# A change to a kernel

A Trainium2 kernel in raw Bass. Each change is traced through the code before it is run; then its result is given, and at the end why.

## The inputs

From the reference program:

~~~python
kernel_name = 'mk_audio_tower_d1_tok_audfeat512_r4_9cf363'
~~~

The reference program's inputs, by name, type and shape:

~~~text
x: float32 [64, 750, 2]
L0_tok_W: float32 [256, 128]
L0_tok_b: float32 [128]
L0_tok_gamma: float32 [128]
L0_tok_beta: float32 [128]
L0_attn_in_proj_w: float32 [384, 128]
L0_attn_in_proj_b: float32 [384]
L0_attn_out_proj_w: float32 [128, 128]
L0_attn_out_proj_b: float32 [128]
L0_attn_t: float32 [8]
L0_ffn_router_w: float32 [16, 128]
L0_ffn_gate_w: float32 [16, 128, 256]
L0_ffn_up_w: float32 [16, 128, 256]
L0_ffn_down_w: float32 [16, 256, 128]
~~~

## The kernel

This version passes the check below. Parts that the changes do not touch are left out, as marked.

~~~python
from contextlib import ExitStack
import numpy as np
import concourse.bass as bass
from concourse import mybir
F32 = mybir.dt.float32
U32 = mybir.dt.uint32
I32 = mybir.dt.int32
ALU = mybir.AluOpType
ACT = mybir.ActivationFunctionType
AX_X = mybir.AxisListType.X
P = 128
B = 64
S = 10
T = S // 2
D = 128
H = 8
DH = D // H
E = 16
F = 256
TOPK = 2
TOK = B * S
CHUNKS = S + 1
WROW = 2 * F + F
MAXB = TOK // P
NOV = (TOK * TOPK - E) // P
BLK = E + 1
ROWS = E * TOK
ROW = D + 3
TAIL = 4
NBUF = 4
FILL = 10
EPS_TOK = 1e-3
EPS_LN = 1e-5
FAR = -1e30
C_ID = 0
C_TRI = C_ID + P
C_ONE = C_TRI + P
# ... lines 38 to 44 stand in the diff
C_BLK = C_THR + MAXB - 1
C_DST = C_BLK + NOV
C_TOK = C_DST + TOPK * T
C_WQKV = C_TOK + T
C_WOUT = C_WQKV + 3 * D
C_WROUTE = C_WOUT + D
C_BQKV = C_WROUTE + E
C_END = C_BQKV + 3
def constants():
# ... lines 54 to 56 left out
    c[:, C_TRI:C_TRI + P] = p[:, None] < p[None, :]
    c[:, C_ONE:C_ONE + P] = 1.0
    c[:, C_HEAD + (S - 1) * H:C_HEAD + S * H] = (p[:, None] // DH == np.arange(H)[None, :]) * DH ** -0.5
    c[:, C_IOTA:C_IOTA + E] = np.arange(E)
# ... lines 61 to 63 left out
    c[0:2, C_DIST:C_DIST + T * S] = (-(q - np.arange(S)[None, None, :]) ** 2.0).reshape(2, T * S)
    c[:, C_HALF:C_HALF + T] = -0.5
    c[:, C_THR:C_THR + MAXB - 1] = P * np.arange(1, MAXB)
    c[:, C_BLK:C_BLK + NOV] = np.arange(NOV)
    dst = TOPK * np.arange(T)[None, :] + np.arange(TOPK)[:, None]
    c[:, C_DST:C_TOK] = dst.reshape(1, -1) + TOPK * T * p[:, None]
    c[:, C_TOK:C_WQKV] = P * np.arange(T)[None, :] + p[:, None]
    return c
def audio_tower(nc, first, rows_d, gb, t_head, table, toks, expert_w, out):
    with ExitStack() as ctx:
        def sb(name, shape, dt=F32):
            return ctx.enter_context(nc.sbuf_tensor(name, shape, dt))
        def sem(name):
            return ctx.enter_context(nc.semaphore(name))
        ps = ctx.enter_context(nc.psum_tensor("ps", [P, 8, 512], F32))
# ... lines 79 to 85 stand in the diff
        headT = sb("headT", [2, H])
        cst = sb("cst", [P, C_END])
        expW = sb("expW", [P, E * WROW])
        stats = sb("stats", [P, T, 6])
        mv = sb("mv", [P, T, 2])
# ... lines 91 to 102 stand in the diff
        bias = sb("bias", [2, T, S * H])
# ... lines 104 to 132 stand in the diff
        novi = sb("novi", [1, E])
        eom = sb("eom", [1, NOV, E])
        eov = sb("eov", [1, NOV, E])
# ... lines 136 to 156 left out
        disp = nc.dram_tensor("disp", [ROWS, ROW], F32).ap()
# ... lines 158 to 168 left out
        s_filled = sem("s_filled")
# ... lines 170 to 179 left out
        qk_ps = sem("qk_ps")
        k_ready = sem("k_ready")
        q_ready = sem("q_ready")
        v_ps = sem("v_ps")
        v_ready = sem("v_ready")
        bias_ready = sem("bias_ready")
        prod_first = sem("prod_first")
        prod_ready = sem("prod_ready")
        sT_ps = sem("sT_ps")
        sT_ready = sem("sT_ready")
        scores_ps = sem("scores_ps")
# ... lines 191 to 212 stand in the diff
        ctl_ready = sem("ctl_ready")
        s_disp = sem("s_disp")
        xs_in = [sem(f"xs_in{u}") for u in range(NBUF)]
# ... lines 216 to 233 left out
        yb_in = [sem(f"yb_in{n}") for n in range(2)]
        fin_ready = sem("fin_ready")
        s_out = sem("s_out")
# ... lines 237 to 267 stand in the diff
        def stream_ps(t):
            return ps[:, SCORES[t], 3 * P:3 * P + D]
        OVER_ROWS = 3
        def combined(t):
            return ps[:, (1, 5)[t // 4], (t % 4) * D:(t % 4 + 1) * D]
        block = ctx.enter_context(nc.Block())
        @block.sync
        def _(sp):
# ... lines 276 to 279 left out
            sp.dma_start(disp.rearrange("(p n r) c -> p n (r c)", p=P, r=FILL),
                         blank[:, :, :].rearrange("p r c -> p (r c)").unsqueeze(1)
                         .broadcast_to([P, ROWS // P // FILL, FILL * ROW])).then_inc(s_filled, 16)
# ... lines 283 to 287 left out
            sp.dma_start(ybuf.rearrange("(p n) c -> p n c", p=P),
                         zeros[:, :].unsqueeze(1).broadcast_to([P, TOPK * T, D])).then_inc(y_clear, 16)
            sp.wait_ge(s_disp, 16 * T * TOPK)
            for u in range(NBUF):
                sp.dma_start(xs[:, u, :], disp[u * TOK:u * TOK + P, :]).then_inc(xs_in[u], 16)
            with sp.Fori(1, E // NBUF) as g:
                for u in range(NBUF):
                    row = sp.snap((g * NBUF + u) * TOK)
                    sp.wait_ge(xs_used, g * NBUF + (u - NBUF + 1))
                    sp.dma_start(xs[:, u, :], disp[bass.ds(row, P), :]).then_inc(xs_in[u], 16)
            sp.wait_ge(ctl_ready, 1)
            n_over = sp.value_load(ctl[0:1, 0:1], min_val=0, max_val=NOV)
            row = sp.value_load(ctl[0:1, 1 + NOV:2 + NOV], min_val=0, max_val=ROWS // P - 1) * P
            sp.wait_ge(xs_used, E - NBUF + 1)
            sp.dma_start(xs[:, 0, :], disp[bass.ds(row, P), :]).then_inc(xs_in[0], 16)
# ... lines 303 to 307 left out
            with sp.If(n_over > 1):
                with sp.Fori(1, NOV) as i:
                    with sp.If(i < n_over):
                        row = sp.snap(sp.value_load(ctl[0:1, bass.ds(i + (1 + NOV), 1)],
                                                    min_val=0, max_val=ROWS // P - 1) * P)
                        sp.wait_ge(comb_ps, i + (TAIL - 1))
                        sp.dma_start(xs[:, 0, :], disp[bass.ds(row, P), :]).then_inc(xs_over, 16)
            sp.wait_ge(fin_ready, 1)
            sp.dma_start(out.rearrange("b (t r) d -> r b t d", r=2)[0], fin[0:B, :, :]).then_inc(s_out, 16)
            sp.wait_ge(s_out, 16 * 2)
        @block.gpsimd
        def _(pool):
            nc.gpsimd.memset(blank[:, :, :], 0.0).then_inc(s_blank, 1)
            pool.wait_ge(s_blank, 1)
            nc.gpsimd.memset(blank[:, :, D:ROW], float(4 * TOPK * TOK)).then_inc(s_blank, 1)
            pool.wait_ge(in_table, 16)
            def power(n, a, b):
                pool.wait_ge(var_ready, n)
                nc.gpsimd.tensor_tensor(rstd[:, a:b], mve[:, a:b], cst[:, C_HALF + a:C_HALF + b],
                                        ALU.pow).then_inc(rstd_ready, 1)
            for n in range(4):
                power(1 + n, *HALVES[n % 2])
            pool.wait_ge(in_ln, 16)
            pool.wait_ge(h_ready, 2)
            nc.gpsimd.tensor_tensor(hb[:, :, :], h[:, :, :], gbo[:, 2, :].unsqueeze(1).broadcast_to([P, T, D]),
# ... lines 333 to 373 stand in the diff
                    in_=ys[:, u, :], in_offset=None, bounds_check=TOPK * TOK - 1,
                    oob_is_err=False).then_inc(done, 16)
            pool.wait_ge(y_clear, 16)
            with pool.Fori(0, SENT_Y // NBUF) as g:
                for u in range(NBUF):
                    pool.wait_ge(y_ready, g * NBUF + (u + 1))
                    pool.sem_inc(y_taken, 1)
# ... lines 381 to 385 left out
        def _(act):
            act.wait_ge(tokB_clear, 1)
            act.dma_start(tokB[0:1, :], rows_d).then_inc(in_rows, 16)
# ... lines 389 to 444 stand in the diff
                nc.scalar.copy(xsT[:, b, :], ps[:, bank, 0:P]).then_inc(xsT_ready, 1)
                nc.scalar.copy(meta[:, bass.ds(e, 1), :].rearrange("p a c -> p (a c)"),
                               xs[:, src, D:ROW]).then_inc(xs_used, 1)
# ... lines 448 to 450 left out
            def take_result(b, n, e):
                act.wait_ge(y_ps, e + 1)
                nc.scalar.copy(yt[:, n, :], ps[:, RESULT[b], 0:D]).then_inc(yt_ready, 1)
# ... lines 454 to 476 left out
            act.dma_start(out.rearrange("b (t r) d -> r b t d", r=2)[1], fin[B:P, :, :]).then_inc(s_out, 16)
        @block.vector
        def _(dve):
            count = [0]
            def mark(ins):
                count[0] += 1
                ins.then_inc(dv, 1)
                return count[0]
            def need(step):
# ... lines 486 to 491 stand in the diff
            def centre(n, a, b):
                for t in range(a, b):
                    dve.wait_ge(proj_ps, t + 1)
                    got = mark(nc.vector.bn_stats(stats[:, t, :], ps[:, t, 0:D]))
                    if t > a:
                        need(aggregated)
                        mark(nc.vector.scalar_tensor_tensor(pg[:, t - 1, :], ps[:, t - 1, 0:D], mv[:, t - 1, 0:1],
                                                            gbo[:, 0, :], ALU.subtract, ALU.mult))
                    need(got)
                    aggregated = mark(nc.vector.bn_aggr(mv[:, t, :], stats[:, t, :]))
                need(aggregated)
                nc.vector.tensor_scalar(mve[:, a:b], mv[:, a:b, 1], EPS_TOK, None, ALU.add).then_inc(var_ready, 1)
                return mark(nc.vector.scalar_tensor_tensor(pg[:, b - 1, :], ps[:, b - 1, 0:D], mv[:, b - 1, 0:1],
                                                           gbo[:, 0, :], ALU.subtract, ALU.mult))
            def scale(n, a, b, centred):
# ... lines 507 to 512 left out
                nc.vector.sem_inc(h_ready, 1)
# ... lines 514 to 519 left out
                nc.vector.tensor_scalar(mve[:, a:b], mv[:, a:b, 1], EPS_LN, None, ALU.add).then_inc(var_ready, 1)
            def normal(n, a, b):
                dve.wait_ge(rstd_ready, n)
                for t in range(a, b):
                    nc.vector.tensor_scalar(xn[:, t, :], h[:, t, :], mv[:, t, 0:1], rstd[:, t:t + 1],
                                            ALU.subtract, ALU.mult).then_inc(xn_ready, 1)
# ... lines 526 to 536 left out
            need(mark(nc.vector.tensor_tensor(sig[:, 0, :], headT[:, :], headT[:, :], ALU.mult)))
            need(mark(nc.vector.scalar_tensor_tensor(sig[:, 1, :], sig[:, 0, :], 2.0, sig[:, 0, :],
                                                     ALU.mult, ALU.mult)))
            need(mark(nc.vector.tensor_scalar(sig[:, 2, :], sig[:, 1, :], 1e-37, None, ALU.max)))
            need(mark(nc.vector.reciprocal(sig[:, 3, :], sig[:, 2, :])))
            dve.wait_ge(in_table, 16)
            need(mark(nc.vector.tensor_tensor(
                bias[:, :, :].rearrange("r t (k h) -> r (t k) h", h=H),
                cst[0:2, C_DIST:C_DIST + T * S].unsqueeze(2).broadcast_to([2, T * S, H]),
                sig[:, 3, :].unsqueeze(1).broadcast_to([2, T * S, H]), ALU.mult)))
            nc.vector.tensor_scalar(bias[:, :, :], bias[:, :, :], FAR, None, ALU.max).then_inc(bias_ready, 1)
# ... lines 548 to 652 stand in the diff
            need(mark(nc.vector.tensor_tensor(ovm[:, :, :], chosen[:, :].unsqueeze(2).broadcast_to([1, E, MAXB - 1]),
                                              cst[0:1, C_THR:C_BLK].unsqueeze(1).broadcast_to([1, E, MAXB - 1]),
                                              ALU.is_gt)))
            need(mark(nc.vector.tensor_reduce(nov[:, :], ovm[:, :, :], AX_X, ALU.add)))
            need(mark(nc.vector.tensor_tensor_scan(novi[:, :], cst[0:1, C_ONE:C_ONE + E], nov[:, :], 0.0,
                                                   ALU.mult, ALU.add)))
            mark(nc.vector.tensor_copy(ctl[0:1, 0:1], novi[0:1, E - 1:E]))
            need(mark(nc.vector.tensor_tensor(
                eom[:, :, :], novi[0:1, :].unsqueeze(1).broadcast_to([1, NOV, E]),
                cst[0:1, C_BLK:C_BLK + NOV].unsqueeze(2).broadcast_to([1, NOV, E]), ALU.is_le)))
            mark(nc.vector.tensor_tensor(eov[:, :, :], eom[:, :, :], nov[0:1, :].unsqueeze(1)
                                         .broadcast_to([1, NOV, E]), ALU.mult))
            need(mark(nc.vector.tensor_reduce(eof[:, :], eom[:, :, :], AX_X, ALU.add)))
            mark(nc.vector.tensor_reduce(eob[:, :], eov[:, :, :], AX_X, ALU.add))
            need(mark(nc.vector.tensor_scalar(eof2[:, :], eof[:, :], float(E - 1), None, ALU.min)))
# ... lines 668 to 673 left out
            nc.vector.sem_inc(ctl_ready, 1)
            def gated(b, e):
                dve.wait_ge(sg_ready, e + 1)
                nc.vector.tensor_tensor(hid[:, b % 2, :], sg[:, b, :], ps[:, GATE[b], F:2 * F],
                                        ALU.mult).then_inc(hid_ready, 1)
# ... lines 679 to 682 left out
            def result(b, u, e):
                dve.wait_ge(y_ps, e + 1)
                nc.vector.tensor_copy(yi[:, u:u + 1], meta[:, bass.ds(e, 1), 0:1].rearrange("p a c -> p (a c)"))
                nc.vector.tensor_scalar(ys[:, u, :], ps[:, RESULT[b], 0:D],
                                        meta[:, bass.ds(e, 1), 1:2].rearrange("p a c -> p (a c)"), None,
                                        ALU.mult).then_inc(y_ready, 1)
# ... lines 689 to 694 left out
            def spread(n, e):
# ... lines 696 to 698 left out
                nc.vector.tensor_scalar(comb[:, n, :], iota[:, :], m[:, 2:3], m[:, 1:2],
                                        ALU.is_equal, ALU.mult).then_inc(comb_ready, 1)
# ... lines 701 to 715 left out
            dve.wait_ge(h2_ready, T)
# ... lines 717 to 730 left out
            need(summed)
            nc.vector.tensor_tensor(fin[:, 0:4, :], acc[:, 0:4, :],
                                    ps[:, 1, :].rearrange("p (t d) -> p t d", t=4), ALU.add)
            nc.vector.tensor_tensor(fin[:, 4, :], acc[:, 4, :], combined(4), ALU.add).then_inc(fin_ready, 1)
        @block.tensor
        def _(pe):
            mm = nc.tensor.matmul
            def keep_clock(n, bank=IDLE):
                for _ in range(n):
                    mm(ps[:, bank, 0:P], zeros[:, :], zeros[:, :], start=True, stop=True)
            pe.wait_ge(zeros_set, 1)
            keep_clock(8)
            pe.wait_ge(in_rows, 16)
# ... lines 744 to 755 stand in the diff
                nc.tensor.transpose(ps[:, t, P:2 * P], xn[:, t, :], ident).then_inc(xnT_ps, 1)
            def values(k):
                return mm(ps[:, VALUES + k // 4, (k % 4) * D:(k % 4 + 1) * D],
                          xnT[:, k, :, :].rearrange("p r b -> p (r b)"),
# ... lines 760 to 769 stand in the diff
            def scores(i, first=0, end=S):
                o = ps[0:S * H, SCORES[i], P:2 * P]
# ... lines 772 to 785 stand in the diff
                if end == S:
                    last.then_inc(sT_ps, 1)
            def scores_T(i):
# ... lines 789 to 866 stand in the diff
                nc.tensor.transpose(ps[:, bank, 0:P], xs[:, src, 0:D], ident).then_inc(xsT_ps, 1)
            def gate_up(b, e, w):
                pe.wait_ge(xsT_ready, e + 1)
                mm(ps[:, GATE[b], :], xsT[:, b, :], expW[:, bass.ds(w * WROW, 2 * F)],
                   start=True, stop=True).then_inc(g_ps, 1)
            def hidden_T(b, e):
                pe.wait_ge(hid_ready, e + 2)
                for c in range(2):
                    last = nc.tensor.transpose(ps[:, HID_T, c * P:(c + 1) * P],
                                               hid[:, b, c * P:(c + 1) * P], ident)
                last.then_inc(hidT_ps, 1)
            def down(b, e, w):
                pe.wait_ge(hidT_ready, e + 1)
                for c in range(2):
                    last = mm(ps[:, RESULT[b], 0:D], hidT[:, b, c, :],
                              expW[:, bass.ds(w * WROW + (2 * F + c * D), D)], start=(c == 0), stop=(c == 1))
                last.then_inc(y_ps, 1)
            def combine(n, made, first=False):
                pe.wait_ge(yt_ready, made)
                pe.wait_ge(comb_ready, made)
                for t in range(T):
                    last = mm(combined(t), comb[:, n, t * P:(t + 1) * P], yt[:, n, :], start=first and t % 4 == 0,
                              stop=True, skip_group_check=True)
                last.then_inc(comb_ps, 1)
# ... lines 891 to 934 left out
_ARGS = ["first", "rows", "gb", "t_head", "table", "toks", "expert_w"]
def kernel(x, L0_tok_W, L0_tok_b, L0_tok_gamma, L0_tok_beta, L0_attn_in_proj_w, L0_attn_in_proj_b,
           L0_attn_out_proj_w, L0_attn_out_proj_b, L0_attn_t, L0_ffn_router_w, L0_ffn_gate_w,
           L0_ffn_up_w, L0_ffn_down_w):
    import numpy as _np
# ... lines 940 to 942 left out
    a = _np.ascontiguousarray
    xf = _np.asarray(x).reshape(B, -1)[:, :CHUNKS * P]
    ex = [a(_np.asarray(L0_ffn_gate_w).transpose(1, 0, 2)),
          a(_np.asarray(L0_ffn_up_w).transpose(1, 0, 2)),
          a(_np.asarray(L0_ffn_down_w).reshape(E, 2, P, D).transpose(2, 0, 1, 3).reshape(P, E, 2 * D))]
    inb = _np.asarray(L0_attn_in_proj_b)
    x_t = xf.reshape(B, CHUNKS, P).transpose(2, 1, 0).reshape(P, CHUNKS * B)
# ... lines 950 to 956 stand in the diff
                                  _np.asarray(L0_ffn_router_w).T, inb.reshape(3, D).T], axis=1),
        "toks": _np.arange(TOK, dtype=_np.float32),
        "expert_w": _np.concatenate(ex, axis=2).reshape(P, E * WROW),
# ... lines 960 to 966 left out
    out = nc.dram_tensor("out_dram", (B, S, D), _mybir.dt.float32, kind="ExternalOutput").ap()
# ... lines 968 to 970 left out
~~~

## The check

Each version is built for the chip and then run in the instruction-level simulator with its race detector on. The run must end, and the outputs must be finite and agree with the reference within bounds. A version can fail by a data race, a semaphore race, a deadlock, NaN or inf, wrong values, a read of memory that it has not written, or a refusal by the build. The simulator fills memory that was never written with NaN and refuses most reads of bytes that still belong to an earlier tile. The race detector takes semaphore waits and drains, with what follows from them, as order. Queue order serves between TensorE's matmuls and transposes, except in the row-tile case below; on another engine it does not order a compute instruction's write after an earlier compute instruction's read, whatever the distance. It also counts as data races, when nothing orders them, two engines on one PSUM bank and 32-partition quadrant, reads included; two matmuls from different row tiles of one tiling mode into one bank and quadrant; and two Pool instructions in which different Q7 cores both read or both write the same 16 partitions, the cores being counted from each operand's start partition. A wait on an engine's compute instruction covers its earlier compute instructions. Most reads of SBUF or PSUM bytes last written under another tensor's name are refused, padding included.

## Change 1, to the kernel above

~~~diff
--- before.py
+++ after.py
@@ -38,7 +38,7 @@
 C_HEAD = C_ONE + P
 C_IOTA = C_HEAD + (2 * S - 1) * H
 C_EBASE = C_IOTA + E
-C_PAR = C_EBASE + E
+C_PAR = C_EBASE + TOPK * E
 C_DIST = C_PAR + P
 C_HALF = C_DIST + T * S
 C_THR = C_HALF + T
@@ -79,7 +79,7 @@
         xw = sb("xw", [P, CHUNKS * B + 2 * D])
         xT = xw[:, 0:CHUNKS * B]
         tokW = xw[:, CHUNKS * B:].rearrange("p (c d) -> p c d", c=2)
-        tokB = sb("tokB", [P, D])
+        tokB = sb("tokB", [P, 2 * D])
         ones = sb("ones", [P, P])
         zeros = sb("zeros", [P, P])
         gbo = sb("gbo", [P, 3, D])
@@ -91,12 +91,15 @@
         mve = sb("mve", [P, T])
         rstd = sb("rstd", [P, T])
         nmr = sb("nmr", [P, T])
+        lnv = sb("lnv", [P, T])
+        negm = sb("negm", [P, T])
+        eps = sb("eps", [P, 1])
         pg = sb("pg", [P, T, D])
         h = sb("h", [P, T, D])
         hb = sb("hb", [P, T, D])
         xn = sb("xn", [P, T, D])
         xnT = sb("xnT", [P, S, 2, B])
-        qT = sb("qT", [P, TOK])
+        qT = sb("qT", [P, P])
         kT = sb("kT", [P, TOK])
         actw = sb("actw", [1, 1])
         sig = sb("sig", [2, 4, H])
@@ -104,29 +107,23 @@
         prod = sb("prod", [P, T, S * P])
         sT = sb("sT", [S * H, T, P])
         mx = sb("mx", [P, 2, H])
-        sc = sb("sc", [P, 2, S * H])
-        ex = sb("ex", [P, 2, S * H])
         den = sb("den", [P, 2, H])
         rden = sb("rden", [P, 2, H])
         pn = sb("pn", [P, 2, S * H])
         v = sb("v", [P, S * D])
-        prodv = sb("prodv", [P, 2, S * D])
-        osum = sb("osum", [P, 2, D])
+        prodv = sb("prodv", [P, 3, S * D])
         oT = sb("oT", [P, T, P])
         h2 = sb("h2", [P, T, D])
         pay = sb("pay", [P, TOPK, T, ROW])
         x2T = sb("x2T", [P, T, P])
         top = sb("top", [P, T, 8])
         topi = sb("topi", [P, T, 8], U32)
-        idxf = sb("idxf", [P, T, TOPK])
         oh = sb("oh", [P, T, TOPK, E])
-        mask = sb("mask", [P, T, E])
-        cum = sb("cum", [P, T, E])
+        cum = sb("cum", [P, T, TOPK, E])
         chosen = sb("chosen", [1, E])
         ed = sb("ed", [P, T])
         ed1 = sb("ed1", [P, T])
-        spick = sb("spick", [P, T, TOPK, E])
-        slotf = sb("slotf", [P, T, TOPK])
+        spick = sb("spick", [P, T, TOPK, TOPK, E])
         slot = sb("slot", [P, T, TOPK], U32)
         ovm = sb("ovm", [1, E, MAXB - 1])
         nov = sb("nov", [1, E])
@@ -191,22 +188,23 @@
         sub_ready = sem("sub_ready")
         exp_ready = sem("exp_ready")
         pn_ready = sem("pn_ready")
+        wv_ready = sem("wv_ready")
         pv_ready = sem("pv_ready")
-        osum_ready = sem("osum_ready")
         o_ps = sem("o_ps")
         oT_ready = sem("oT_ready")
         a_ps = sem("a_ps")
-        pl = sem("pl")
+        al = sem("al")
         stats_ready = sem("stats_ready")
-        nmr_ready = sem("nmr_ready")
         x2_ready = sem("x2_ready")
         h2_ready = sem("h2_ready")
         x2T_ps = sem("x2T_ps")
         x2T_ready = sem("x2T_ready")
         lg_ps = sem("lg_ps")
         top_ready = sem("top_ready")
+        ed_made = sem("ed_made")
         ed_ready = sem("ed_ready")
-        mask_ready = sem("mask_ready")
+        oh_ready = sem("oh_ready")
+        cum_ready = sem("cum_ready")
         rank_ps = sem("rank_ps")
         cnt_ps = sem("cnt_ps")
         slot_ready = sem("slot_ready")
@@ -237,31 +235,32 @@
         ident = cst[:, C_ID:C_ID + P]
         outW = cst[:, C_WOUT:C_WOUT + D]
         routeW = cst[:, C_WROUTE:C_WROUTE + E]
-        SCORES = (0, 4, 5, 6, 7)
+        KEYS, VALUES, QUERIES = 0, 2, 6
+        SCORES = (5, 0, 4, 3, 6)
         HEADS, ROUTE = 1, 2
-        VALUES = 5
-        IDLE = 7
-        FREED = 3
-        SENT = (0, 1, 2, 4, 8, TOPK * T)
-        EARLY = 2
+        IDLE = 5
+        FREED = 7
+        ON_POOL = (0, 2)
         GATE, ROWS_T, HID_T, RESULT = (0, 1, 3, 4), 5, 6, (7, 2)
         FIRST_ROWS = (5, 6, 7)
         HALVES = ((0, 3), (3, T))
         SENT_Y = BLK - TAIL
-        def products(engine, i, a=0, b=S):
+        def products(engine, i, query, a=0, b=S):
             return engine.tensor_tensor(
                 prod[:, i, a * P:b * P].rearrange("p (k r b) -> p k r b", k=b - a, r=2),
-                qT[:, i * P:(i + 1) * P].rearrange("p (r b) -> p r b", r=2).unsqueeze(1)
-                .broadcast_to([P, b - a, 2, B]),
+                query.rearrange("p (r b) -> p r b", r=2).unsqueeze(1).broadcast_to([P, b - a, 2, B]),
                 kT[:, a * B:b * B].rearrange("p (k b) -> p k b", k=b - a).unsqueeze(2)
                 .broadcast_to([P, b - a, 2, B]), ALU.mult)
         def filled(t):
-            return cst[:, C_EBASE:C_EBASE + E] if t == 0 else cum[:, t - 1, :]
-        def weighted_values(engine, i):
+            return (cst[:, C_EBASE:C_EBASE + TOPK * E].rearrange("p (j e) -> p j e", j=TOPK) if t == 0
+                    else cum[:, t - 1, :, :])
+        def weights_of(i):
+            return ps[:, SCORES[i], 0:S * H]
+        def weighted_values(engine, i, weights):
             return engine.tensor_tensor(
-                prodv[:, i % 2, :].rearrange("p (n d) -> p n d", d=DH),
+                prodv[:, i % 3, :].rearrange("p (n d) -> p n d", d=DH),
                 v[:, :].rearrange("p (n d) -> p n d", d=DH),
-                pn[:, i % 2, :].unsqueeze(2).broadcast_to([P, S * H, DH]), ALU.mult)
+                weights.unsqueeze(2).broadcast_to([P, S * H, DH]), ALU.mult)
         def twice(t):
             return (xnT[:, 2 * t:2 * t + 2, :, :],
                     ps[:, t, P:2 * P].rearrange("p (r b) -> p r b", r=2).unsqueeze(2).broadcast_to([P, 2, 2, B]))
@@ -333,41 +332,18 @@
                                     ALU.add).then_inc(hb_ready, 1)
             pool.wait_ge(k_ready, 1)
             pool.wait_ge(q_ready, 1)
-            for i in range(EARLY, T):
-                products(nc.gpsimd, i).then_inc(prod_ready, 1)
-            def weigh(i):
-                pool.wait_ge(v_ready, 1)
-                pool.wait_ge(pn_ready, i + 1)
-                weighted_values(nc.gpsimd, i).then_inc(pv_ready, 1)
-            def dispatch(t, j):
-                if t == 0 and j == 0:
-                    pool.wait_ge(s_filled, 16)
+            products(nc.gpsimd, T - 1, qT[:, :]).then_inc(prod_ready, 1)
+            pool.wait_ge(v_ready, 1)
+            for n, i in enumerate(ON_POOL):
+                pool.wait_ge(pn_ready, n + 1)
+                weighted_values(nc.gpsimd, i, pn[:, n, :]).then_inc(pv_ready, 1)
+            pool.wait_ge(s_filled, 16)
+            for t in range(T):
                 pool.wait_ge(slot_ready, t + 1)
-                pool.wait_ge(x2_ready, TOPK * t + j + 1)
-                nc.gpsimd.indirect_dma_start(
-                    out=disp, out_offset=bass.IndirectOffsetOnAxis(ap=slot[:, t, j:j + 1], axis=0),
-                    in_=pay[:, j, t, :], in_offset=None).then_inc(s_disp, 16)
-            def scale_and_shift(t):
-                pool.wait_ge(stats_ready, t + 1)
-                nc.gpsimd.tensor_scalar(mve[:, t:t + 1], mv[:, t, 1:2], EPS_LN, None, ALU.add).then_inc(pl, 1)
-                pool.wait_ge(pl, 3 * t + 1)
-                nc.gpsimd.tensor_tensor(rstd[:, t:t + 1], mve[:, t:t + 1], cst[:, C_HALF + t:C_HALF + t + 1],
-                                        ALU.pow).then_inc(pl, 1)
-                pool.wait_ge(pl, 3 * t + 2)
-                nc.gpsimd.tensor_scalar(nmr[:, t:t + 1], mv[:, t, 0:1], rstd[:, t:t + 1], -1.0,
-                                        ALU.mult, ALU.mult).then_inc(pl, 1)
-                pool.wait_ge(pl, 3 * t + 3)
-                pool.sem_inc(nmr_ready, 1)
-            weigh(1)
-            sent = 0
-            for j in range(T + 1):
-                if j < T:
-                    scale_and_shift(j)
-                if j + 2 < T:
-                    weigh(j + 2)
-                for n in range(sent, SENT[j]):
-                    dispatch(n // TOPK, n % TOPK)
-                sent = SENT[j]
+                for j in range(TOPK):
+                    nc.gpsimd.indirect_dma_start(
+                        out=disp, out_offset=bass.IndirectOffsetOnAxis(ap=slot[:, t, j:j + 1], axis=0),
+                        in_=pay[:, j, t, :], in_offset=None).then_inc(s_disp, 16)
             def scatter(u, done):
                 nc.gpsimd.indirect_dma_start(
                     out=ybuf, out_offset=bass.IndirectOffsetOnAxis(ap=yi[:, u:u + 1], axis=0),
@@ -389,56 +365,79 @@
             act.dma_start(gbo[:, :, :].rearrange("p a d -> p (a d)"), gb.partition_broadcast(P)).then_inc(in_ln, 16)
             act.dma_start(cst[:, :], table).then_inc(in_table, 16)
             act.wait_ge(ones_set, 1)
+            nc.scalar.preload_act_table_set("natural_log_exp_and_others")
             nc.scalar.activation(actw[:, :], ones[0:1, 0:1], ACT.Exp)
             act.wait_ge(in_table, 16)
             for t in range(0, T, 2):
                 act.wait_ge(xnT_ps, t + 1)
                 nc.scalar.copy(*twice(t)).then_inc(xnT_even, 1)
             act.wait_ge(qk_ps, 1)
-            nc.scalar.activation(kT[:, :], ps[:, 0:2, :].rearrange("p a b -> p (a b)")[:, 0:TOK],
+            nc.scalar.activation(kT[:, :], ps[:, KEYS:KEYS + 2, :].rearrange("p a b -> p (a b)")[:, 0:TOK],
                                  ACT.Identity, bias=cst[:, C_BQKV + 1:C_BQKV + 2]).then_inc(k_ready, 1)
+            act.wait_ge(qk_ps, 2)
+            nc.scalar.copy(qT[:, :], ps[:, QUERIES + 1, 0:P]).then_inc(q_ready, 1)
             act.wait_ge(v_ps, 1)
             nc.scalar.copy(v[:, :], ps[:, VALUES:VALUES + 3, :].rearrange("p a b -> p (a b)")[:, 0:S * D]
                            ).then_inc(v_ready, 1)
-            def exponent(i):
-                act.wait_ge(sub_ready, i + 1)
-                nc.scalar.activation(ex[:, i % 2, :], sc[:, i % 2, :], ACT.Exp).then_inc(exp_ready, 1)
             def take_scores(i):
                 act.wait_ge(sT_ps, i + 1)
                 nc.scalar.copy(sT[:, i, :], ps[0:S * H, SCORES[i], P:2 * P]).then_inc(sT_ready, 1)
-            def normalised(t, n):
-                act.wait_ge(nmr_ready, t + 1)
-                nc.scalar.activation(pay[:, n, t, 0:D], stream_ps(t), ACT.Identity,
+            def exponent(i):
+                act.wait_ge(sub_ready, i + 1)
+                nc.scalar.activation(weights_of(i), weights_of(i), ACT.Exp).then_inc(exp_ready, 1)
+            def take_heads(i):
+                act.wait_ge(o_ps, i + 1)
+                nc.scalar.activation(oT[:, i, :], ps[:, HEADS, (i % 2) * P:(i % 2 + 1) * P], ACT.Identity,
+                                     bias=cst[:, C_BQKV + 2:C_BQKV + 3]).then_inc(oT_ready, 1)
+            def normalised(t):
+                act.wait_ge(stats_ready, t + 1)
+                nc.scalar.activation(lnv[:, t:t + 1], mv[:, t, 1:2], ACT.Ln, bias=eps[:, :]).then_inc(al, 1)
+                nc.scalar.activation(negm[:, t:t + 1], mv[:, t, 0:1], ACT.Copy, scale=-1.0)
+                act.wait_ge(al, 3 * t + 1)
+                nc.scalar.activation(rstd[:, t:t + 1], lnv[:, t:t + 1], ACT.Exp, scale=-0.5).then_inc(al, 1)
+                act.wait_ge(al, 3 * t + 2)
+                nc.scalar.activation(nmr[:, t:t + 1], negm[:, t:t + 1], ACT.Copy,
+                                     scale=rstd[:, t:t + 1]).then_inc(al, 1)
+                act.wait_ge(al, 3 * t + 3)
+                nc.scalar.activation(pay[:, 0, t, 0:D], stream_ps(t), ACT.Identity,
                                      bias=nmr[:, t:t + 1], scale=rstd[:, t:t + 1]).then_inc(x2_ready, 1)
-            for i in range(2):
+            def take_normal(t):
+                act.wait_ge(x2T_ps, t + 1)
+                nc.scalar.copy(x2T[:, t, :], ps[:, ROUTE, 0:P]).then_inc(x2T_ready, 1)
+            def odds(t):
+                act.wait_ge(top_ready, t + 1)
+                nc.scalar.activation(ed[:, t:t + 1], top[:, t, 0:1], ACT.Exp, bias=top[:, t, 1:2],
+                                     scale=-1.0).then_inc(ed_made, 1)
+                act.wait_ge(ed_made, t + 1)
+                nc.scalar.activation(ed1[:, t:t + 1], ed[:, t:t + 1], ACT.Identity,
+                                     bias=ones[:, 0:1]).then_inc(ed_ready, 1)
+            for i in range(3):
                 take_scores(i)
                 exponent(i)
-            take_scores(2)
-            for j in range(T + 1):
-                t = j - 1
-                if j >= 1:
-                    normalised(t, 0)
-                    nc.scalar.copy(h2[:, t, :], stream_ps(t)).then_inc(h2_ready, 1)
-                if j == 2:
-                    exponent(4)
-                if j < T:
-                    act.wait_ge(o_ps, j + 1)
-                    nc.scalar.activation(oT[:, j, :], ps[:, HEADS, 0:P], ACT.Identity,
-                                         bias=cst[:, C_BQKV + 2:C_BQKV + 3]).then_inc(oT_ready, 1)
-                if j == 1:
-                    exponent(3)
-                if j >= 1:
-                    act.wait_ge(x2T_ps, t + 1)
-                    nc.scalar.copy(x2T[:, t, :], ps[:, ROUTE, 0:P]).then_inc(x2T_ready, 1)
-                    normalised(t, 1)
-                if j == 0:
-                    exponent(2)
-                if j + 3 < T:
-                    take_scores(j + 3)
-                if j >= 1:
-                    act.wait_ge(top_ready, t + 1)
-                    nc.scalar.activation(ed[:, t:t + 1], top[:, t, 0:1], ACT.Exp, bias=top[:, t, 1:2],
-                                         scale=-1.0).then_inc(ed_ready, 1)
+            take_heads(0)
+            take_scores(3)
+            take_heads(1)
+            exponent(3)
+            normalised(0)
+            take_normal(0)
+            take_scores(4)
+            take_heads(2)
+            odds(0)
+            exponent(4)
+            normalised(1)
+            take_normal(1)
+            take_heads(3)
+            odds(1)
+            normalised(2)
+            take_heads(4)
+            take_normal(2)
+            odds(2)
+            for t in range(3, T):
+                normalised(t)
+                take_normal(t)
+                odds(t)
+            for t in range(T):
+                nc.scalar.copy(h2[:, t, :], stream_ps(t)).then_inc(h2_ready, 1)
             nc.scalar.activation(actw[:, :], ones[0:1, 0:1], ACT.Silu)
             def take_rows(b, src, e, bank=ROWS_T):
                 act.wait_ge(xsT_ps, e + 1)
@@ -486,6 +485,7 @@
                 dve.wait_ge(dv, step)
             nc.vector.memset(tokB[:, :], 0.0).then_inc(tokB_clear, 1)
             nc.vector.memset(zeros[:, :], 0.0).then_inc(zeros_set, 1)
+            nc.vector.memset(eps[:, :], EPS_LN)
             nc.vector.memset(ones[:, :], 1.0).then_inc(ones_set, 1)
             nc.vector.memset(ctl[:, :], 0).then_inc(hid_ready, 1)
             dve.wait_ge(in_ln, 16)
@@ -548,105 +548,96 @@
             nc.vector.tensor_copy(pay[:, :, :, D], cst[:, C_DST:C_TOK].rearrange("p (j t) -> p j t", j=TOPK))
             nc.vector.tensor_copy(pay[:, :, :, D + 2], cst[:, C_TOK:C_WQKV].unsqueeze(1).broadcast_to([P, TOPK, T]))
             dve.wait_ge(qk_ps, 2)
-            nc.vector.tensor_scalar(qT[:, :], ps[:, 2:4, :].rearrange("p a b -> p (a b)")[:, 0:TOK],
-                                    cst[:, C_BQKV:C_BQKV + 1], None, ALU.add).then_inc(q_ready, 1)
             dve.wait_ge(k_ready, 1)
-            dve.wait_ge(q_ready, 1)
-            for i in range(EARLY):
-                for a in range(0, S, S // 2):
-                    products(nc.vector, i, a, a + S // 2).then_inc(prod_first, 1)
+            def multiply(i, a, b):
+                products(nc.vector, i, ps[:, QUERIES, i * P:(i + 1) * P], a, b).then_inc(prod_first, 1)
             def minus_max(i):
                 b = i % 2
                 dve.wait_ge(scores_ps, i + 1)
-                s = ps[:, SCORES[i], 0:S * H].rearrange("p (k h) -> p k h", h=H)
+                s = weights_of(i).rearrange("p (k h) -> p k h", h=H)
                 need(mark(nc.vector.tensor_reduce(mx[:, b, :], s.rearrange("p k h -> p h k"), AX_X, ALU.max)))
-                nc.vector.tensor_tensor(
-                    sc[:, b, :].rearrange("p (k h) -> p k h", h=H), s,
-                    mx[:, b, :].unsqueeze(1).broadcast_to([P, S, H]), ALU.subtract).then_inc(sub_ready, 1)
+                nc.vector.tensor_tensor(s, s, mx[:, b, :].unsqueeze(1).broadcast_to([P, S, H]),
+                                        ALU.subtract).then_inc(sub_ready, 1)
+            def softmax(i):
+                b = i % 2
+                dve.wait_ge(exp_ready, i + 1)
+                s = weights_of(i).rearrange("p (k h) -> p k h", h=H)
+                need(mark(nc.vector.tensor_reduce(den[:, b, :], s.rearrange("p k h -> p h k"), AX_X, ALU.add)))
+                need(mark(nc.vector.reciprocal(rden[:, b, :], den[:, b, :])))
+                inverse = rden[:, b, :].unsqueeze(1).broadcast_to([P, S, H])
+                if i in ON_POOL:
+                    nc.vector.tensor_tensor(pn[:, ON_POOL.index(i), :].rearrange("p (k h) -> p k h", h=H), s, inverse,
+                                            ALU.mult).then_inc(pn_ready, 1)
+                else:
+                    need(mark(nc.vector.tensor_tensor(s, s, inverse, ALU.mult)))
+            def weigh(i):
+                dve.wait_ge(v_ready, 1)
+                if i >= 3:
+                    dve.wait_ge(o_ps, i - 2)
+                weighted_values(nc.vector, i, weights_of(i)).then_inc(wv_ready, 1)
             def stream_stats(t):
                 dve.wait_ge(a_ps, t + 1)
                 need(mark(nc.vector.bn_stats(stats[:, t, :], stream_ps(t))))
                 nc.vector.bn_aggr(mv[:, t, :], stats[:, t, :]).then_inc(stats_ready, 1)
-            def softmax_and_slots(i, t):
-                soft, place = i < T, t >= 0
-                if place:
-                    dve.wait_ge(ed_ready, t + 1)
-                    one = mark(nc.vector.tensor_scalar(ed1[:, t:t + 1], ed[:, t:t + 1], 1.0, None, ALU.add))
-                if soft:
-                    b = i % 2
-                    dve.wait_ge(exp_ready, i + 1)
-                    total = mark(nc.vector.tensor_reduce(den[:, b, :], ex[:, b, :].rearrange("p (k h) -> p h k", h=H),
-                                                         AX_X, ALU.add))
-                if place:
-                    need(one)
-                    best = mark(nc.vector.reciprocal(pay[:, 0, t, D + 1:D + 2], ed1[:, t:t + 1]))
-                    dve.wait_ge(rank_ps, t + 1)
-                    picked = mark(nc.vector.tensor_tensor(
-                        spick[:, t, :, :], oh[:, t, :, :],
-                        ps[:, SCORES[t], 2 * P:2 * P + E].unsqueeze(1).broadcast_to([P, TOPK, E]), ALU.mult))
-                if soft:
-                    need(total)
-                    inverse = mark(nc.vector.reciprocal(rden[:, b, :], den[:, b, :]))
-                if place:
-                    need(best)
-                    mark(nc.vector.tensor_tensor(pay[:, 1, t, D + 1:D + 2], ed[:, t:t + 1], pay[:, 0, t, D + 1:D + 2],
-                                                 ALU.mult))
-                    need(picked)
-                    row = mark(nc.vector.tensor_reduce(slotf[:, t, :], spick[:, t, :, :], AX_X, ALU.add))
-                if soft:
-                    need(inverse)
-                    nc.vector.tensor_tensor(
-                        pn[:, b, :].rearrange("p (k h) -> p k h", h=H),
-                        ex[:, b, :].rearrange("p (k h) -> p k h", h=H),
-                        rden[:, b, :].unsqueeze(1).broadcast_to([P, S, H]), ALU.mult).then_inc(pn_ready, 1)
-                if place:
-                    mark(nc.vector.tensor_tensor(cum[:, t, :], filled(t), mask[:, t, :], ALU.add))
-                    need(row)
-                    nc.vector.tensor_copy(slot[:, t, :], slotf[:, t, :]).then_inc(slot_ready, 1)
-            def weigh(i):
-                dve.wait_ge(v_ready, 1)
-                dve.wait_ge(pn_ready, i + 1)
-                return mark(weighted_values(nc.vector, i))
-            def sum_keys(i):
-                nc.vector.tensor_reduce(osum[:, i % 2, :], prodv[:, i % 2, :].rearrange("p (k c) -> p c k", k=S),
-                                        AX_X, ALU.add).then_inc(osum_ready, 1)
             def route(i):
                 dve.wait_ge(lg_ps, i + 1)
                 lg = ps[:, ROUTE, P:P + E]
                 nc.vector.max(top[:, i, :], lg).then_inc(top_ready, 1)
                 dve.wait_ge(top_ready, i + 1)
                 need(mark(nc.vector.max_index(topi[:, i, :], top[:, i, :], lg)))
-                need(mark(nc.vector.tensor_copy(idxf[:, i, :], topi[:, i, 0:TOPK])))
+                nc.vector.tensor_tensor(
+                    oh[:, i, :, :], cst[:, C_IOTA:C_IOTA + E].unsqueeze(1).broadcast_to([P, TOPK, E]),
+                    topi[:, i, 0:TOPK].unsqueeze(2).broadcast_to([P, TOPK, E]), ALU.is_equal).then_inc(oh_ready, 1)
+                dve.wait_ge(x2_ready, i + 1)
+                nc.vector.tensor_copy(pay[:, 1, i, 0:D], pay[:, 0, i, 0:D])
+            def slots(t):
+                dve.wait_ge(oh_ready, t + 1)
+                if t >= 1:
+                    dve.wait_ge(cum_ready, t)
+                nc.vector.tensor_tensor(cum[:, t, :, :], filled(t), oh[:, t, :, :], ALU.add).then_inc(cum_ready, 1)
+                dve.wait_ge(ed_ready, t + 1)
+                need(mark(nc.vector.reciprocal(pay[:, 0, t, D + 1:D + 2], ed1[:, t:t + 1])))
+                nc.vector.tensor_tensor(pay[:, 1, t, D + 1:D + 2], ed[:, t:t + 1], pay[:, 0, t, D + 1:D + 2], ALU.mult)
+                dve.wait_ge(rank_ps, t + 1)
+                rank = ps[:, SCORES[t], 2 * P:2 * P + TOPK * E].rearrange("p (j e) -> p j e", j=TOPK)
                 need(mark(nc.vector.tensor_tensor(
-                    oh[:, i, :, :], cst[:, C_IOTA:C_IOTA + E].unsqueeze(1).broadcast_to([P, TOPK, E]),
-                    idxf[:, i, :].unsqueeze(2).broadcast_to([P, TOPK, E]), ALU.is_equal)))
-                nc.vector.tensor_tensor(mask[:, i, :], oh[:, i, 0, :], oh[:, i, 1, :], ALU.add).then_inc(mask_ready, 1)
+                    spick[:, t, :, :, :], oh[:, t, :, :].unsqueeze(2).broadcast_to([P, TOPK, TOPK, E]),
+                    rank.unsqueeze(1).broadcast_to([P, TOPK, TOPK, E]), ALU.mult)))
+                with nc.allow_low_precision(reason="row numbers: whole, below 2**24, so exact in fp32 and uint32"):
+                    nc.vector.tensor_reduce(slot[:, t, :], spick[:, t, :, :, :].rearrange("p j i e -> p j (i e)"),
+                                            AX_X, ALU.add).then_inc(slot_ready, 1)
+            for i in range(3):
+                multiply(i, 0, S // 2)
+                multiply(i, S // 2, S)
             minus_max(0)
-            softmax_and_slots(0, -1)
-            weighted = weigh(0)
+            multiply(3, 0, S // 2)
+            softmax(0)
+            multiply(3, S // 2, S)
             minus_max(1)
-            for j in range(T + 2):
-                if j < T:
-                    if j == 0:
-                        need(weighted)
-                    else:
-                        dve.wait_ge(pv_ready, j)
-                    sum_keys(j)
-                if j == 1:
-                    minus_max(3)
-                if j == 0:
-                    softmax_and_slots(1, -1)
-                    minus_max(2)
-                else:
-                    softmax_and_slots(j + 2, j - 2)
-                if j < T:
-                    stream_stats(j)
-                if j == 0:
-                    softmax_and_slots(2, -1)
-                if 1 <= j <= T:
-                    route(j - 1)
-                if j >= 1 and j + 3 < T:
-                    minus_max(j + 3)
+            softmax(1)
+            weigh(1)
+            minus_max(2)
+            softmax(2)
+            stream_stats(0)
+            minus_max(3)
+            stream_stats(1)
+            softmax(3)
+            weigh(3)
+            route(0)
+            minus_max(4)
+            slots(0)
+            softmax(4)
+            weigh(4)
+            stream_stats(2)
+            route(1)
+            slots(1)
+            stream_stats(3)
+            route(2)
+            stream_stats(4)
+            slots(2)
+            for t in range(3, T):
+                route(t)
+                slots(t)
             dve.wait_ge(cnt_ps, 1)
             cnt = ps[0:1, ROUTE, P + 2 * E:P + 3 * E]
             need(mark(nc.vector.tensor_tensor(chosen[:, :], cnt, cst[0:1, C_EBASE:C_EBASE + E], ALU.subtract)))
@@ -744,12 +735,15 @@
             pe.wait_ge(ones_set, 1)
             pe.wait_ge(in_first, 16)
             for t in range(T):
-                mm(ps[:, t, 0:D], ones[:, :], tokB[:, :], start=True, stop=False)
+                mm(ps[:, t, 0:D], ones[:, :], tokB[:, 0:D], start=True, stop=False)
                 for c in range(2):
                     a = (2 * t + c) * B
                     last = mm(ps[:, t, 0:D], xT[:, a:a + P], tokW[:, c, :], start=False, stop=(c == 1))
                 last.then_inc(proj_ps, 1)
-            keep_clock(24)
+            for a, n in ((0, 4), (4, 1)):
+                mm(ps[:, QUERIES + a // 4, 0:n * P], tokB[:, D:2 * D],
+                   ones[:, :].unsqueeze(1).broadcast_to([P, n, P]), start=True, stop=False)
+            keep_clock(19)
             pe.wait_ge(in_table, 16)
             for t in range(T):
                 pe.wait_ge(xn_ready, t + 1)
@@ -760,10 +754,10 @@
                           cst[:, C_WQKV + 2 * D:C_WQKV + 3 * D], start=True, stop=True)
             pe.wait_ge(xnT_even, 3)
             pe.wait_ge(xnT_odd, 2)
-            for n, part in enumerate((1, 0)):
+            for part, bank in ((1, KEYS), (0, QUERIES)):
                 w = cst[:, C_WQKV + part * D:C_WQKV + (part + 1) * D]
-                mm(ps[:, 2 * n, :], w, xnT[:, 0:8, 0, :], start=True, stop=True)
-                mm(ps[:, 2 * n + 1, 0:TOK - 512], w, xnT[:, 8:S, 0, :], start=True, stop=True).then_inc(qk_ps, 1)
+                mm(ps[:, bank, :], w, xnT[:, 0:8, 0, :], start=(part == 1), stop=True)
+                mm(ps[:, bank + 1, 0:TOK - 512], w, xnT[:, 8:S, 0, :], start=(part == 1), stop=True).then_inc(qk_ps, 1)
             for k in range(S):
                 last = values(k)
             last.then_inc(v_ps, 1)
@@ -772,14 +766,15 @@
                 if first == 0:
                     if i == 0:
                         pe.wait_ge(bias_ready, 1)
+                    if i == 1:
                         pe.wait_ge(k_ready, 1)
                     if i == 2:
                         pe.wait_ge(v_ready, 1)
                     mm(o, bias[:, i, :], cst[0:2, C_PAR:C_PAR + P], start=True, stop=False)
-                    if i >= EARLY:
-                        pe.wait_ge(prod_ready, i + 1 - EARLY)
+                    if i == T - 1:
+                        pe.wait_ge(prod_ready, 1)
                 for k in range(first, end):
-                    if i < EARLY and k % (S // 2) == 0:
+                    if i < T - 1 and k % (S // 2) == 0:
                         pe.wait_ge(prod_first, 2 * i + k // (S // 2) + 1)
                     w = C_HEAD + (S - 1 - k) * H
                     last = mm(o, cst[:, w:w + S * H], prod[:, i, k * P:(k + 1) * P], start=False, stop=(k == S - 1))
@@ -789,78 +784,84 @@
                 pe.wait_ge(sT_ready, i + 1)
                 nc.tensor.transpose(ps[:, SCORES[i], 0:S * H], sT[:, i, :],
                                     cst[0:S * H, C_ID:C_ID + S * H]).then_inc(scores_ps, 1)
-            def heads_T(i):
-                pe.wait_ge(osum_ready, i + 1)
-                nc.tensor.transpose(ps[:, HEADS, 0:P], osum[:, i % 2, :], ident).then_inc(o_ps, 1)
-            def stream(i):
+            def sum_keys(i):
+                if i in ON_POOL:
+                    pe.wait_ge(pv_ready, ON_POOL.index(i) + 1)
+                else:
+                    pe.wait_ge(wv_ready, max(1, i - 1))
+                if i >= 2:
+                    pe.wait_ge(oT_ready, i - 1)
+                for k in range(S):
+                    last = mm(ps[:, HEADS, (i % 2) * P:(i % 2 + 1) * P], prodv[:, i % 3, k * P:(k + 1) * P], ident,
+                              is_transpose=True, start=(k == 0), stop=(k == S - 1))
+                last.then_inc(o_ps, 1)
+            def project(i):
                 if i == 0:
                     pe.wait_ge(hb_ready, 1)
-                pe.wait_ge(sub_ready, i + 1)
                 mm(stream_ps(i), ident, hb[:, i, :], start=True, stop=False)
-            def project(i):
                 pe.wait_ge(oT_ready, i + 1)
                 mm(stream_ps(i), oT[:, i, :], outW, start=False, stop=True).then_inc(a_ps, 1)
             def normal_T(i):
-                pe.wait_ge(x2_ready, TOPK * i + 1)
+                pe.wait_ge(x2_ready, i + 1)
                 nc.tensor.transpose(ps[:, ROUTE, 0:P], pay[:, 0, i, 0:D], ident).then_inc(x2T_ps, 1)
             def logits(i):
                 pe.wait_ge(x2T_ready, i + 1)
                 mm(ps[:, ROUTE, P:P + E], x2T[:, i, :], routeW, start=True, stop=True).then_inc(lg_ps, 1)
-            def first_rows(i):
+            def ranks(i):
+                o = ps[:, SCORES[i], 2 * P:2 * P + TOPK * E]
                 if i >= 1:
-                    pe.wait_ge(slot_ready, i)
-                pe.wait_ge(x2_ready, TOPK * (i + 1))
-                mm(ps[:, SCORES[i], 2 * P:2 * P + E], cst[:, C_ONE:C_ONE + P], filled(i), start=True, stop=False)
-            def ranks(i):
-                o = ps[:, SCORES[i], 2 * P:2 * P + E]
-                pe.wait_ge(mask_ready, i + 1)
-                mm(o, cst[:, C_TRI:C_TRI + P], mask[:, i, :], start=False, stop=True).then_inc(rank_ps, 1)
+                    pe.wait_ge(cum_ready, i)
+                mm(o, cst[:, C_ONE:C_ONE + P], filled(i).rearrange("p j e -> p (j e)"), start=True, stop=False)
+                pe.wait_ge(oh_ready, i + 1)
+                mm(o, cst[:, C_TRI:C_TRI + P], oh[:, i, :, :].rearrange("p j e -> p (j e)"),
+                   start=False, stop=True).then_inc(rank_ps, 1)
             scores(0)
-            scores(1, 0, 1)
+            scores(1, 0, 2)
             scores_T(0)
-            scores(1, 1, S)
-            scores(2, 0, 3)
+            scores(1, 2, S)
+            scores(2, 0, 2)
             scores_T(1)
-            scores(2, 3, S)
-            scores(3, 0, 4)
+            scores(2, 2, S)
+            scores(3, 0, 2)
             scores_T(2)
-            for j in range(T + 1):
-                if j < T:
-                    stream(j)
-                if j >= 2:
-                    keep_clock(3, FREED)
-                if j < T:
-                    heads_T(j)
-                if j == 0:
-                    scores(3, 4, 6)
-                if j >= 1:
-                    normal_T(j - 1)
-                if j == 1:
-                    scores(4, 5, 7)
-                if j >= 2:
-                    keep_clock(1, FREED)
-                if j < T:
-                    project(j)
-                if j >= 1:
-                    logits(j - 1)
-                if j == 1:
-                    scores(4, 7, 8)
-                if j == 0:
-                    scores(3, 6, S)
-                    scores(4, 0, 5)
-                    scores_T(3)
-                if j == 1:
-                    scores(4, 8, S)
-                    scores_T(4)
-                if j >= 1:
-                    first_rows(j - 1)
-                    if j >= 2:
-                        keep_clock(3, FREED)
-                    ranks(j - 1)
-            pe.wait_ge(slot_ready, T)
-            mm(ps[:, ROUTE, P + 2 * E:P + 3 * E], cst[:, C_ONE:C_ONE + P], filled(T),
-               start=True, stop=True).then_inc(cnt_ps, 1)
-            keep_clock(16)
+            scores(3, 2, 6)
+            sum_keys(0)
+            scores(3, 6, S)
+            project(0)
+            sum_keys(1)
+            scores(4, 0, 2)
+            scores_T(3)
+            project(1)
+            scores(4, 2, 5)
+            normal_T(0)
+            scores(4, 5, 8)
+            logits(0)
+            scores(4, 8, S)
+            sum_keys(2)
+            scores_T(4)
+            ranks(0)
+            project(2)
+            normal_T(1)
+            logits(1)
+            sum_keys(3)
+            project(3)
+            ranks(1)
+            sum_keys(4)
+            normal_T(2)
+            logits(2)
+            project(4)
+            ranks(2)
+            for t in range(3, T):
+                normal_T(t)
+                logits(t)
+                ranks(t)
+            pe.wait_ge(cum_ready, T)
+            for j in range(TOPK):
+                last = mm(ps[:, ROUTE, P + 2 * E:P + 3 * E], cst[:, C_ONE:C_ONE + P], filled(T)[:, j, :],
+                          start=(j == 0), stop=(j == TOPK - 1))
+            last.then_inc(cnt_ps, 1)
+            keep_clock(16, FREED)
+            pe.wait_ge(h2_ready, T)
             pe.wait_ge(in_expert, 16 * (E // NBUF))
             def rows_T(src, e, landed, count, bank=ROWS_T):
                 pe.wait_ge(landed, count)
@@ -950,7 +951,7 @@
     tok_w = _np.asarray(L0_tok_W).reshape(2, P, D).transpose(1, 0, 2).reshape(P, 2 * D)
     data = {
         "first": _np.concatenate([x_t, tok_w], axis=1),
-        "rows": _np.asarray(L0_tok_b).reshape(1, D),
+        "rows": _np.concatenate([_np.asarray(L0_tok_b), inb[:D]]).reshape(1, 2 * D),
         "gb": _np.concatenate([_np.asarray(v) for v in (L0_tok_gamma, L0_tok_beta, L0_attn_out_proj_b)]),
         "t_head": _np.asarray(L0_attn_t),
         "table": _np.concatenate([constants(), _np.asarray(L0_attn_in_proj_w).T, _np.asarray(L0_attn_out_proj_w).T,
~~~

### Trace

1. Hunks in order.
- `C_PAR` moves up by E columns, so the `C_EBASE` region is TOPK*E wide.
- `tokB` becomes [P, 2D] and `rows` carries the query bias.
- New SBUF names are `lnv`, `negm` and `eps`. `qT` shrinks to [P, P].
- `sc`, `ex`, `osum`, `idxf`, `mask` and `slotf` go. `prodv` gets 3 slots, and `cum` and `spick` gain an axis.
- Semaphores `wv_ready`, `al`, `ed_made`, `oh_ready` and `cum_ready` are added. `osum_ready`, `pl`, `nmr_ready` and `mask_ready` go.
- Banks: KEYS 0-1, VALUES 2-4, QUERIES 6-7, SCORES (5,0,4,3,6), HEADS 1, ROUTE 2, IDLE 5, FREED 7.
- Pool keeps one product, two weighings and the dispatches.
- ACT gets an in-place exp, the normalising scalars, `odds`, and the h2 copies in a final loop.
- DVE multiplies out of PSUM and runs a flat schedule.
- PE seeds the query bias, sums keys by accumulating transposes, and runs a flat schedule.
- The host `rows` widens.

2. Query bias. `mm(ps[:, QUERIES + a // 4, 0:n * P], tokB[:, D:2 * D], ...start=True` covers bank 6 in full and bank 7 columns 0:128. Only row 0 of `tokB` is nonzero, so each column gets the bias. The query matmuls then use `start=(part == 1)`, False. Does anything clear banks 6 and 7 in between? keep_clock writes bank 5, projections and transposes write banks 0-4, and keys write 0-1. The bits survive and the sum is right.

3. Reuse of banks 0-4. Keys wait for `xnT_even` 3 and `xnT_odd` 2, which cover the transposes' readers. Values into banks 2-4 follow in PE order.

4. Query readers. DVE `multiply(i...)` reads bank 6 after `qk_ps` 2, with one PSUM input and kT in SBUF, which is legal. ACT copies bank 7 to `qT`. scores(4) writes bank 6. Before it, scores(3,6,S) follows the k=5 wait `prod_first` >= 8, the last multiply. Pool's product waits on `q_ready`.

5. Score banks. scores(1) writes bank 0 after `k_ready`; scores(2) writes bank 4 after `v_ready`; scores(3) writes bank 3 later. In minus_max, `tensor_tensor(s, s, mx...)` works in place with one PSUM input after `need` on the reduce. ACT exp waits on `sub_ready` and softmax on `exp_ready`. mx, den and rden alternate by i % 2, and the intervening `need` waits cover the earlier readers.

6. Does project(i) write a bank whose weights are still being read? project(0) follows sum_keys(0), which waits on `pv_ready` 1, after `pn_ready` 1, after softmax(0). For i=1, 3, 4 the `wv_ready` counts are 1, 2, 3. For i=2 it is `pv_ready` 2. Each project follows its own sum_keys.

7. `prodv` slots are 0,1,2,0,1. weigh(3) waits `o_ps` >= 1 and weigh(4) waits `o_ps` >= 2, freeing slots 0 and 1.

8. HEADS is bank 1. sum_keys(1) follows project(0), which waited `oT_ready` 1; sum_keys(2) follows project(1), with `oT_ready` 2; sum_keys(3) and (4) follow projects 2 and 3. No ACT read overlaps. The accumulating transposes are fp32. The Trainium skill says that 1- and 2-byte transposes never accumulate, and that an fp32 transpose sets the bit; it does not state the fp32 accumulation outright, so a small value risk stays.

9. ROUTE is bank 2. normal_T(1) must follow `max_index` of route(0). ranks(0) precedes it and waits `oh_ready` 1, which DVE increments after `need` on max_index. ranks(1) precedes normal_T(2), and ranks(2) precedes normal_T(3).

10. ACT scalars. `eps` is set before the `ones_set` increment that ACT awaits. `negm` has no increment, but Exp after it gives `al` 3t+2, and a wait on that covers it. Trips: t=0 gives 1,2,3; t=4 gives 13,14,15. `odds` orders ed by `ed_made`.

11. Deadlock walk. DVE softmax(2) needs exponent(2), in ACT's first loop. minus_max(3) needs scores_T(3), which needs take_scores(3), after take_heads(0), after Pool's first weighing. route(0) needs logits(0), after scores(4,5,8), needing Pool's product. minus_max(4) needs scores_T(4) after sum_keys(2), needing `pv_ready` 2. slots(0) needs odds(0) and ranks(0), both reachable. softmax(4) needs exponent(4), after odds(0). The tail t=3,4 goes normalised, take_normal, logits, route, odds, ranks, slots. No cycle appears.

12. Rank banks against the stream readers. ranks(i) writes `ps[:, SCORES[i], 2P:...]`, the bank that also holds stream_ps(i). It follows logits(i), which waited `x2T_ready` i+1, after normalised(i), so the bn_stats and normalised reads are over. One more reader of the stream exists: `nc.scalar.copy(h2[:, t, :], stream_ps(t))`, now after every odds. Which order does it have against ranks(t) and slots(t)?

13. For t=0..3: ACT reaches the h2 loop after odds(4), which waits `top_ready` 5. DVE increments that in route(4), after slots(3), whose spick read was closed by `need`, and which had waited `rank_ps` 4. Banks 5, 0, 4 and 3 are quiet.

14. For t=4, bank 6: `top_ready` 5 comes from `max` in route(4). After it DVE runs max_index, `oh`, the x2 copy, then slots(4): `wait_ge(ed_ready, 5)`, `wait_ge(rank_ps, 5)`, and a read of ps[:, 6, 256:288]. PE's ranks(4) first matmul needs only `cum_ready` 4, and its second waits `oh_ready` 5; both write bank 6. ACT's h2 copy of ps[:, 6, 384:512] waits on no semaphore beyond `ed_made` 5. Neither `rank_ps` nor `slot_ready` is awaited by ACT.

15. Does an edge run the other way? DVE waits `ed_ready` 5, incremented before the h2 copies, so it covers none of them. PE's `pe.wait_ge(h2_ready, T)` stands after the counts and keep_clock, later than ranks(4). `dve.wait_ge(h2_ready, T)` also stands after slots(4) and the table work. So ACT's read of bank 6 is unordered with PE's write and with DVE's read of the same bank and all four quadrants. The columns are disjoint, but the Trainium skill's PSUM page says that any two engines on one bank and quadrant collide, even at disjoint columns and even read with read.

16. Remaining places. The count matmuls sum both `filled(T)` halves; the second half of the EBASE constants is in lines left out. `slot` as U32 is under the low-precision allowance. Dispatch waits `slot_ready`, which follows the DVE copy of pay 1 and, through `x2_ready`, pay 0. keep_clock on bank 7 follows the qT copy through `prod_ready`. SBUF both shrinks and grows by small amounts.

17. Weighing. The fault of steps 14-15 exists on every schedule as a missing order, and the detector judges by waits. A build refusal (table preload, activation forms) or wrong values from fp32 transpose accumulation is only possible. The forecast is a data race on PSUM bank 6, between the last h2 copy on ACT and ranks(4) on PE or the spick read on DVE.

Verdict before the run: it fails with a data race (chance of passing: 8 in 100).

### Result

The version failed with a data race.

~~~text
PsumBankConflict: PSUM bank conflict (core 0): Activation READ(ps) and the earlier PE WRITE(ps) both use PSUM bank 6, partitions 0-31, and nothing orders them: the earlier instruction is PE instruction #202 and engine Activation is only synchronized with PE instructions through #201.
Prior Instruction I-1382 :  PE Matmult wait:S[cum_ready]>=4 out=[dt.float32@ps_set+3328:[[4096, 128], [1, 32]]] in=[dt.float32@cum_set+96:[[160, 128], [1, 32]], dt.float32@cst_set+256:[[1326, 128], [1, 128]]] start_tensor_calc=True stop_tensor_calc=False tile_size=(128, 128) tile_position=(0, 0) 
Current Instruction I-432 : ACT TensorCopy out=[dt.float32@h2_set+512:[[640, 128], [1, 128]]] in=[dt.float32@ps_set+3456:[[4096, 128], [1, 128]]]  update:S[h2_ready]++1
~~~

## Trying a fix

Steps 14-15 found it: PE #202, waiting on `cum_ready` 4, is the first matmul of `ranks(4)`, and I-432 is the h2 copy at t=4. The copy needs an order after the rank writes and the spick read; `slot_ready` t+1 supplies both.

~~~diff
--- before.py
+++ after.py
@@ -438,4 +438,5 @@
                 odds(t)
             for t in range(T):
+                act.wait_ge(slot_ready, t + 1)
                 nc.scalar.copy(h2[:, t, :], stream_ps(t)).then_inc(h2_ready, 1)
             nc.scalar.activation(actw[:, :], ones[0:1, 0:1], ACT.Silu)
~~~

`slot_ready` 5 follows the spick read, which follows `rank_ps` 5, so the copy comes after both users of bank 6. `h2_ready` then also orders the later row transposes on PE after that read. No cycle arises: `slots(4)` needs `ed_ready` 5, made before the loop, and no wait on `h2_ready` precedes it. The accumulating fp32 transposes of `sum_keys` and left-out lines remain the risk, since values were not yet compared. Chance of passing: 83 in 100.

The patched version passed the check.

The run confirms the cure in the simulator, outputs included; it was not run on a chip. The added wait gives up any overlap of the last h2 copy with `ranks(4)` and `slots(4)`. For t = 0 to 3 the new waits add no order, because `top_ready` 5 already lies behind `slots(3)`. No other place to mend shows.

## Why change 1 failed

The deciding rule is that two engines may not be on one PSUM bank and 32-partition quadrant with no order between them, reads included. The check states it, and the PSUM page of the Trainium skill does too.

Before the change the h2 copy stood ahead of the `x2T_ready` increment on ACT. PE's `first_rows` came after `logits`, which waits on `x2T_ready`, so the copy was finished before the ranks were written.

On a chip. The skill page reports `PSUM_COLLISION` and wrong read data for such overlaps, disjoint columns included. Whether these two overlap in time was not run.

The trace in hindsight. Steps 14 and 15 decided it, and both hold. The second pair in step 15, the DVE read of the ranks against the same copy, is not in the message; the patched version orders it by the same wait on `slot_ready`.

The doubt in step 8 over accumulating fp32 transposes is settled for the simulator: the patched version keeps `sum_keys` and its outputs agree with the reference. The same pass bears out step 16 on the second half of the `C_EBASE` constants, whose lines are not printed, and rules out the build refusal that step 17 held possible.

To carry over. When a PSUM access is moved in an engine's queue, list every read and write by another engine in that bank and 32-partition quadrant, other columns included, and find the wait that orders each. Test the last trip separately, because earlier trips may be covered by waits of their successors.
